# A change to a kernel

A Trainium2 kernel in raw Bass. Each change is traced through the code before it is run; then its result is given, and at the end why.

## The inputs

From the reference program:

~~~python
kernel_name = 'mk_xattn_seq_d4_seqx_r4_8c0454'
~~~

The reference program's inputs, by name, type and shape:

~~~text
x: float32 [32, 256, 256]
ctx_1024: float32 [32, 120, 256]
mask_SxS_ik1: int32 [256, 256]
mask_BxSxS2_bk1: bool [32, 256, 120]
L0_xattn_ln1_g: float32 [256]
L0_xattn_ln1_b: float32 [256]
L0_xattn_ln2_g: float32 [256]
L0_xattn_ln2_b: float32 [256]
L0_xattn_W_attn: float32 [256, 768]
L0_xattn_b_attn: float32 [768]
L0_xattn_W_aproj: float32 [256, 256]
L0_xattn_b_aproj: float32 [256]
L0_xattn_Wq: float32 [256, 256]
L0_xattn_bq: float32 [256]
L0_xattn_Wk: float32 [256, 256]
L0_xattn_bk: float32 [256]
L0_xattn_Wv: float32 [256, 256]
L0_xattn_bv: float32 [256]
L0_xattn_Wcproj: float32 [256, 256]
L0_xattn_bcproj: float32 [256]
L0_xattn_W_fc: float32 [256, 1024]
L0_xattn_b_fc: float32 [1024]
L0_xattn_W_mproj: float32 [1024, 256]
L0_xattn_b_mproj: float32 [256]
L1_xattn_q_w: float32 [256, 256]
L1_xattn_q_b: float32 [256]
L1_xattn_k_w: float32 [256, 256]
L1_xattn_k_b: float32 [256]
L1_xattn_v_w: float32 [256, 256]
L1_xattn_v_b: float32 [256]
L1_xattn_o_w: float32 [256, 256]
L1_xattn_o_b: float32 [256]
L1_xattn_cq_w: float32 [256, 256]
L1_xattn_cq_b: float32 [256]
L1_xattn_ck_w: float32 [256, 256]
L1_xattn_ck_b: float32 [256]
L1_xattn_cv_w: float32 [256, 256]
L1_xattn_cv_b: float32 [256]
L1_xattn_co_w: float32 [256, 256]
L1_xattn_co_b: float32 [256]
L1_xattn_lin1_w: float32 [256, 1024]
L1_xattn_lin1_b: float32 [1024]
L1_xattn_lin2_w: float32 [1024, 256]
L1_xattn_lin2_b: float32 [256]
L1_xattn_ln1_g: float32 [256]
L1_xattn_ln1_b: float32 [256]
L1_xattn_ln2_g: float32 [256]
L1_xattn_ln2_b: float32 [256]
L1_xattn_ln3_g: float32 [256]
L1_xattn_ln3_b: float32 [256]
L2_xattn_wq: float32 [256, 256]
L2_xattn_wk: float32 [256, 256]
L2_xattn_wv: float32 [256, 256]
L2_xattn_wo: float32 [256, 256]
L2_xattn_gamma: float32 [256]
L2_xattn_beta: float32 [256]
L3_xattn_w_q: float32 [256, 1024]
L3_xattn_w_k: float32 [256, 1024]
L3_xattn_w_v: float32 [256, 1024]
L3_xattn_w_fc: float32 [1024, 256]
L3_xattn_ln_gamma: float32 [256]
L3_xattn_ln_beta: float32 [256]
~~~

## The kernel

This version passes the check below. Parts that the changes do not touch are left out, as marked.

~~~python
from contextlib import ExitStack
import concourse.bass as bass
from concourse import mybir
ALU = mybir.AluOpType
ACT = mybir.ActivationFunctionType
AX_X = mybir.AxisListType.X
F32 = mybir.dt.float32
BF16 = mybir.dt.bfloat16
U8 = mybir.dt.uint8
I32 = mybir.dt.int32
P = 128
NB, T, C = 32, 256, 256
S2 = 120
H = 16
D = C // H
D3 = 64
FF = 4 * C
QT = T // P
FT = C // P
PAIR = 2
TURNS = NB // PAIR
HG = 4
G = H // HG
FT3 = H * D3 // P
PARTS = 3
Q_SLOTS = (0, 0, 0, 1, 2, 1)
K_SLOTS = (2, 1, 0, 0, 0, 1)
SLOTS = len(Q_SLOTS)
KS = SLOTS * D
BIG = 2.0 ** 100
GELU_A = 0.044715
GELU_C = (2.0 / 3.141592653589793) ** 0.5
def slots_of(part, slots):
    at = [n for n, x in enumerate(slots) if x == part]
    return slice(at[0], at[-1] + 1, at[1] - at[0] if len(at) > 1 else 1)
def stack_place(h):
    return h % (H // FT) * FT + h // (H // FT)
class Att:
    def __init__(self, key, kind, q, k, v, o, bias="", masked=False, d=D, res="xb", v_bias=None, after=None):
        self.key, self.kind, self.masked, self.d, self.res = key, kind, masked, d, res
        self.q, self.k, self.v, self.o = q, k, v, o
        self.v_bias = v_bias
        self.after = after
        self.cross = kind == "cross"
        self.nk = S2 if self.cross else T
        self.scale = float(d) ** -0.5
    def max_jobs(self):
        jobs = []
        for t in range(QT):
            nk = P if self.kind == "causal" and t == 0 else self.nk
            n = 4 if nk <= P else 2
            for h in range(0, H, n):
                jobs.append((t, list(range(h, h + n)), nk))
        return jobs
    def exp_units(self):
        n = 2 if self.cross else 1
        return [list(range(h, h + n)) for h in range(0, H, n)]
# ... lines 58 to 85 left out
TIMES = {
# ... lines 87 to 95 left out
TAKES = {
# ... lines 97 to 102 left out
LAG = {"denominators": 1200, "normalise3": 3000, "negate_max": 1300, "project_out": 100}
# ... lines 104 to 107 left out
    def start(s):
        (kind, _, key, _, j), _ = left[s][0]
        at = max([usable[s].get(x, 0) for x in TAKES.get(kind, ())] + [0]) + LAG.get(kind, 0)
        if kind == "probs_v":
            at = max(at, usable[s].get(("scores_exp", j), 0))
        if TIMES[kind][0]:
            at = max(at, pe, banks[TIMES[kind][1]][0] if kind != "probs_v" else 0)
        return at
    while left[0] or left[1]:
        s = min((s for s in range(PAIR) if left[s]), key=lambda s: (start(s), -len(left[s])))
        at = start(s)
        step = left[s].pop(0)
        kind, j = step[0][0], step[0][4]
        on_pe, engine, on_engine, then = TIMES[kind]
# ... lines 122 to 134 left out
    def __init__(self, sem, signals, step=1):
        self.sem, self.step = sem, step
        self.tags = [tag for tag, _, _ in signals]
        self.at = {tag: i for i, tag in enumerate(self.tags)}
        self.place = {tag: place for tag, place, _ in signals}
        self.late = [late for _, _, late in signals]
        self.per_turn = step * len(signals)
        self.start = 1 + step * sum(self.late)
        assert len(self.at) == len(signals)
    def same_turn(self, tag):
        return self.place[tag] <= Here.place
    def after(self, turn, tag):
        i = self.at[tag] + 1
        if Here.mode == "first":
            return self.start + (self.step * (i - sum(self.late[:i])) if self.same_turn(tag) else 0)
        if Here.mode == "last" and self.same_turn(tag):
            return 1 + turn * self.per_turn + self.step * sum(self.late[:i])
        return turn * self.per_turn + (1 + self.step * i - (0 if self.same_turn(tag) else self.per_turn))
    def before(self, turn):
        return self.start if Here.mode == "first" else 1 + turn * self.per_turn
def step_signals(u, act):
    kind, s, key, a, j = u
    t = (kind, s, key, j)
    sig = {}
    if kind in ("context", "norm", "turn", "project_q", "project_k", "project_q3", "project_k3", "scores_exp", "ff_in"):
        sig["a"] = [t]
    if kind in ("project_v", "project_v3", "scores_max", "negate_max", "denominators", "normalise", "normalise3", "project_out",
                "ff_out", "mask"):
        sig["d"] = [t]
    if kind == "probs_v":
        heads = a.exp_units()[j]
        per = 8 if a.d == D else 4
        if (heads[-1] + 1) % per == 0:
            sig["o"] = [(kind, s, key, heads[-1] // per)]
        if a.d != D and heads[-1] == H - 1:
            sig["den"] = [t]
    if kind == "stats":
        sig["moments"] = sig["rstd"] = [t]
    if kind == "norm":
        sig["xhat"] = [t]
    if kind in ("norm", "turn", "final") and a.get("xb"):
        sig["xb"] = [t]
    if kind == "final":
        sig["xhat"] = [t]
    if kind in ("project_q", "project_k"):
        sig["hi"] = sig["mid"] = sig["rest"] = sig["lo"] = [t]
    if kind == "negate_max":
        sig["negmax"] = [t]
    if kind == "store":
        sig["store"] = [t]
    links = {"stats": 1, "negate_max": 4, "ff_in": 1 if act == "gelu" else 0}.get(kind, 0)
    sig["dve_step"] = [t + (n,) for n in range(links)]
    scaled = kind in ("norm", "final") and a.get("xb") and a["xb"][0] == "scale"
    sig["pool_step"] = [t] if kind == "stats" or scaled else []
    if kind == "mask":
        sig["mask"] = [t]
    if kind == "ff_mid" and act == "gelu":
        sig["tanh"] = [t]
        sig["ff"] = [t]
    if kind == "ff_in" and act == "gelu":
        sig["poly"] = [t]
    return sig
def run_pass(nc, name, streams, res, act):
    late_from = res["late_from"]
    cut = [u[0] + u[2] for u in streams[1]].index(late_from)
    woven = weave([(u, False) for u in streams[0]],
                  [(u, True) for u in streams[1][cut:]] + [(u, False) for u in streams[1][:cut]])
    units = [u for u, _ in woven]
    late = [x for _, x in woven]
    def steps(mode):
        Here.mode = mode
        for Here.place, u in enumerate(units):
            if mode == "middle" or (mode == "last") == late[Here.place]:
                yield u
    order = {k: [] for k in ("store", "dve_step", "pool_step", "a", "d", "o", "den", "moments", "rstd", "xhat", "xb", "hi", "mid", "rest", "lo", "negmax",
                             "mask", "tanh", "ff", "poly")}
    for place, u in enumerate(units):
        for k, tags in step_signals(u, act).items():
            order[k] += [(tag, place, late[place]) for tag in tags]
    width = 512
    with ExitStack() as ctx:
        def sb(n, shape, dt=F32):
            return ctx.enter_context(nc.sbuf_tensor(f"{name}_{n}", shape, dt))
        def two(n, shape, dt=F32):
            return [sb(f"{n}{s}", shape, dt) for s in range(PAIR)]
        def sem(n):
            return ctx.enter_context(nc.semaphore(f"{name}_{n}"))
        wide = res["wide"]
        x_in = two("x_in", [P, QT, C])
        c_in = two("c_in", [S2, C])
        xb = two("xb", [P, QT, C])
# ... lines 226 to 239 left out
        moments = two("moments", [P, QT, 6])
        meanvar = two("meanvar", [P, QT, 2])
        veps = two("veps", [P, QT])
        rstd = two("rstd", [P, QT])
        rden = two("rden", [P, T])
# ... lines 245 to 254 left out
        ot_n = two("ot_n", [P, G, T])
        qs = [qstack[s][:, :].bitcast(BF16).rearrange("p (h t) -> p h t", h=H) for s in range(PAIR)]
        ks = [{nk: kstack[s][:, 0:H * nk].rearrange("p (h t) -> p h t", h=H) for nk in ([S2] if wide else [S2, T])}
              for s in range(PAIR)]
        def part_cols(s, i, part, nt):
            return parts[s][:, i, part, 0:FT * nt].rearrange("p (f t) -> p f t", f=FT)
        ffh = [qstack[s][:, :].rearrange("p (f t) -> p f t", f=8) for s in range(PAIR)]
        q3 = ffh
        if not wide:
            g32 = [kstack[s][:, :].bitcast(F32).rearrange("p (c x f t) -> p c x f t", c=2, x=2, f=2) for s in range(PAIR)]
        na = 2 if wide else 3
        bank_a = [ctx.enter_context(nc.psum_tensor(f"{name}_bank_a{i}", [P, 512], F32)) for i in range(na)]
        bank_d = [ctx.enter_context(nc.psum_tensor(f"{name}_bank_d{i}", [P, 512], F32)) for i in range(2)]
        bank_o = [ctx.enter_context(nc.psum_tensor(f"{name}_bank_o{i}", [P, 512], F32)) for i in range(3)]
        bank_den = ctx.enter_context(nc.psum_tensor(f"{name}_bank_den", [P, 512], F32)) if wide else None
        rings = {"a": bank_a, "d": bank_d, "o": bank_o, "den": [bank_den]}
        def counts(n, key, step=1):
            return Count(sem(n), order[key], step)
        full = {r: counts(f"{r}_full", r) for r in rings}
        done = {r: counts(f"{r}_done", r) for r in rings}
        a_full, d_full, o_full, den_full = full.values()
        a_done, d_done, o_done, den_done = done.values()
        moments_ready = counts("moments_ready", "moments")
        rstd_ready = counts("rstd_ready", "rstd")
        xhat_ready = counts("xhat_ready", "xhat")
        xb_ready = counts("xb_ready", "xb")
        hi_ready = counts("hi_ready", "hi")
        rest_ready = counts("rest_ready", "rest")
        mid_ready = counts("mid_ready", "mid")
        lo_ready = counts("lo_ready", "lo")
        negmax_ready = counts("negmax_ready", "negmax")
        mask_ready = counts("mask_ready", "mask")
        tanh_ready = counts("tanh_ready", "tanh")
        poly_ready = counts("poly_ready", "poly")
        ff_ready = counts("ff_ready", "ff")
        stacks, spilled = {}, {}
        for s in range(PAIR):
            for w in ("project_q", "project_k"):
                stacks[w, s] = Count(sem(f"stack_{w[-1]}{s}"), [x for x in order["hi"] if x[0][:2] == (w, s)], 16)
                spilled[w, s] = Count(sem(f"spilled_{w[-1]}{s}"), [x for x in order["hi"] if x[0][:2] == (w, s)], 16 * PARTS)
        loaded, per_load = [sem(f"loaded{s}") for s in range(PAIR)], 16 * res["loads"]
        stored = [Count(sem(f"stored{s}"), [x for x in order["store"] if x[0][1] == s], 16) for s in range(PAIR)]
        setup_dma, setup_v, setup_g, settled = sem("setup_dma"), sem("setup_v"), sem("setup_g"), sem("settled")
        dve_step, pool_step = counts("dve_step", "dve_step"), counts("pool_step", "pool_step")
# ... lines 299 to 301 left out
            def __init__(self):
                self.last = {}
            def new(self, count, tag=None):
                if tag is not None and Here.mode == "first" and not count.same_turn(tag):
                    return False
                at = -1 if tag is None else count.at[tag] - (0 if count.same_turn(tag) else len(count.tags))
                if self.last.get(id(count), -1 << 20) >= at:
                    return False
                self.last[id(count)] = at
                return True
        def settle(eng):
            eng.sem_inc(settled, 1)
        def slot_of(r, tag):
            return rings[r][full[r].at[tag] % len(rings[r])]
        @block.sync
        def _(sp):
            w = Seen()
            def load(turn, s):
                sp.dma_start(x_in[s][:, :, :], res["x"](turn, s)).then_inc(loaded[s], 16)
                sp.dma_start(c_in[s][:, :], res["ctx"](turn, s)).then_inc(loaded[s], 16)
                if wide:
                    sp.dma_start(m_in[s][:, :, :], res["mask"](turn, s)).then_inc(loaded[s], 16)
# ... lines 324 to 336 left out
            def body(turn, mode, prefetch=True):
                w.last = {}
                for kind, s, key, a, j in steps(mode):
                    tag = (kind, s, key, j)
                    if kind in ("project_q", "project_k"):
# ... lines 342 to 344 left out
                        if done_before.at[tag]:
                            if w.new(done_before, done_before.tags[done_before.at[tag] - 1]):
                                sp.wait_ge(done_before.sem, done_before.after(turn, done_before.tags[done_before.at[tag] - 1]))
                                sp.sem_inc(settled, 1)
                        else:
# ... lines 350 to 378 left out
                    if kind == "store":
                        if res["final_ln"]:
                            sp.wait_ge(xb_ready.sem, xb_ready.after(turn, ("final", s, "ln3", 0)))
                        else:
                            sp.wait_ge(d_done.sem, d_done.after(turn, ("ff_out", s, "ff", 0)))
                        sp.sem_inc(settled, 1)
                        sp.dma_start(res["out"](turn - 1 if late[Here.place] else turn, s), (xb if wide or res["final_ln"] else xn)[s][:, :, :])\
# ... lines 386 to 397 left out
            def link(ins):
                k[0] += 1
                ins.then_inc(setup_g, 1)
# ... lines 401 to 467 left out
        def _(act_e):
# ... lines 469 to 471 left out
            def affine(out, in_, scale, bias):
                return nc.scalar.activation(out, in_, ACT.Identity, scale=scale, bias=bias)
            def body(turn, mode):
                w.last = {}
                for kind, s, key, a, j in steps(mode):
# ... lines 477 to 510 left out
                    elif kind == "project_k3":
                        for odd in range(2):
                            r = slice(64 * odd, 64 * odd + 64)
                            ins = nc.scalar.activation(kmask3[s][r, 8 * j + odd:8 * j + 8:2, :],
                                                       bank[r, 0:4 * S2].rearrange("p (f t) -> p f t", f=4), ACT.Copy)
                        ins.then_inc(a_done.sem, 1)
                    elif kind == "scores_exp":
                        if a.cross:
# ... lines 519 to 521 left out
                        nc.scalar.activation(probs[s][0:rows, j % 3, 0:n], bank[0:rows, 0:n], ACT.Exp,
                                                              scale=a.scale).then_inc(a_done.sem, 1)
                    elif kind == "probs_v":
                        heads = a.exp_units()[j]
                        per = 8 if a.d == D else 4
                        if (heads[-1] + 1) % per == 0:
                            n = heads[-1] // per
                            ot = (kind, s, key, n)
                            if w.new(o_full, ot):
                                act_e.wait_ge(o_full.sem, o_full.after(turn, ot))
                            nc.scalar.activation(ot_raw[s][:, 512 * n:512 * n + 512],
                                                                  slot_of("o", ot)[:, :], ACT.Copy).then_inc(o_done.sem, 1)
                    elif kind == "ff_in":
                        for f in range(2):
# ... lines 536 to 539 left out
                            else:
# ... lines 541 to 544 left out
                                ins = nc.scalar.activation(g32[s][:, j % 2, 1, f, :], src, ACT.Square, bias=b)
                        ins.then_inc(a_done.sem, 1)
                    elif kind == "ff_mid" and act == "gelu":
                        if w.new(poly_ready, ("ff_in", s, key, j)):
# ... lines 549 to 556 left out
        def _(dve):
# ... lines 558 to 567 left out
            def body(turn, mode):
                w.last = {}
                for kind, s, key, a, j in steps(mode):
                    tag = (kind, s, key, j)
                    if kind == "stats":
# ... lines 573 to 575 left out
                        for t in range(QT):
                            ins = v.bn_stats(moments[s][:, t, :], x[:, t, :])
                        ins.then_inc(dve_step.sem, 1)
                        dve.wait_ge(dve_step.sem, dve_step.after(turn, tag + (0,)))
                        settle(dve)
                        for t in range(QT):
# ... lines 582 to 593 left out
                    elif kind == "mask":
# ... lines 595 to 597 left out
                        if w.new(d_full, tag):
                            dve.wait_ge(d_full.sem, d_full.after(turn, tag))
                        v.tensor_copy(m_cols[s][:, :], slot_of("d", tag)[0:S2, 0:T // 2].bitcast(BF16)).then_inc(d_done.sem, 1)
                    elif kind in ("project_q", "project_k"):
                        i = 0 if kind == "project_q" else 1
# ... lines 603 to 605 left out
                        if w.new(a_done, tag):
                            dve.wait_ge(a_done.sem, a_done.after(turn, tag))
                        v.tensor_copy(pt[0], x32).then_inc(hi_ready.sem, 1)
                        if w.new(hi_ready, tag):
# ... lines 610 to 614 left out
                    elif kind == "project_v":
                        if w.new(d_full, tag):
                            dve.wait_ge(d_full.sem, d_full.after(turn, tag))
                        bank = slot_of("d", tag)
                        kt, rows = (1, S2) if a.cross else (QT, P)
# ... lines 620 to 623 left out
                        else:
                            for t in range(kt):
                                ins = v.tensor_tensor(dst[:, t], src[:, t],
                                                      a.v_bias[0:rows, :].rearrange("p (h d) -> p h d", d=D), ALU.add)
                        ins.then_inc(d_done.sem, 1)
                    elif kind == "project_v3":
                        if w.new(d_full, tag):
                            dve.wait_ge(d_full.sem, d_full.after(turn, tag))
                        v.tensor_copy(v3[s][:, 512 * j:512 * j + 512], slot_of("d", tag)[0:S2, :]).then_inc(d_done.sem, 1)
                    elif kind == "scores_max":
                        t, heads, nk = a.max_jobs()[j]
                        if w.new(d_full, tag):
                            dve.wait_ge(d_full.sem, d_full.after(turn, tag))
                        bank = slot_of("d", tag)
                        v.tensor_reduce(mx[s][:, t, heads[0]:heads[-1] + 1],
                                                         bank[:, 0:len(heads) * nk].rearrange("p (h k) -> p h k", k=nk),
                                                         AX_X, ALU.max).then_inc(d_done.sem, 1)
                    elif kind == "negate_max":
                        lim = 2.0 ** 90 if a.masked == "each" else 3.0e38
                        if w.new(d_done, ("scores_max", s, key, len(a.max_jobs()) - 1)):
                            dve.wait_ge(d_done.sem, d_done.after(turn, ("scores_max", s, key, len(a.max_jobs()) - 1)))
                        pt = nm_parts[s]
                        v.tensor_scalar(nmf[s][:, :, :], mx[s][:, :, :], -1.0, lim, ALU.mult, ALU.min).then_inc(dve_step.sem, 1)
                        dve.wait_ge(dve_step.sem, dve_step.after(turn, tag + (0,)))
                        v.tensor_copy(pt[:, :, 0, :], nmf[s][:, :, :]).then_inc(dve_step.sem, 1)
                        dve.wait_ge(dve_step.sem, dve_step.after(turn, tag + (1,)))
                        v.tensor_tensor(nmf[s][:, :, :], nmf[s][:, :, :], pt[:, :, 0, :], ALU.subtract).then_inc(dve_step.sem, 1)
                        dve.wait_ge(dve_step.sem, dve_step.after(turn, tag + (2,)))
                        v.tensor_copy(pt[:, :, 1, :], nmf[s][:, :, :]).then_inc(dve_step.sem, 1)
                        dve.wait_ge(dve_step.sem, dve_step.after(turn, tag + (3,)))
                        v.tensor_tensor(pt[:, :, 2, :], nmf[s][:, :, :], pt[:, :, 1, :], ALU.subtract).then_inc(negmax_ready.sem, 1)
                        if w.new(d_full, tag):
                            dve.wait_ge(d_full.sem, d_full.after(turn, tag))
                        v.tensor_copy(nm_t[s][0:PARTS * H, :],
                                                       slot_of("d", tag)[0:PARTS * H, 0:T // 2].bitcast(BF16)).then_inc(d_done.sem, 1)
                    elif kind == "probs_v":
                        if tag in den_full.at:
                            if w.new(den_full, tag):
                                dve.wait_ge(den_full.sem, den_full.after(turn, tag))
                            v.reciprocal(rden[s][0:H, :], bank_den[0:H, 0:T]).then_inc(den_done.sem, 1)
                    elif kind == "denominators":
                        if w.new(d_full, tag):
                            dve.wait_ge(d_full.sem, d_full.after(turn, tag))
                        v.reciprocal(rden[s][:, :], slot_of("d", tag)[:, 0:T]).then_inc(d_done.sem, 1)
                    elif kind == "normalise":
                        if w.new(o_done, ("probs_v", s, key, j)):
                            dve.wait_ge(o_done.sem, o_done.after(turn, ("probs_v", s, key, j)))
                        if w.new(d_full, tag):
                            dve.wait_ge(d_full.sem, d_full.after(turn, tag))
                        v.tensor_tensor(ot_n[s][:, 2 * j:2 * j + 2, :], otr[s][:, 2 * j:2 * j + 2, :],
                                        slot_of("d", tag)[:, :].rearrange("p (g t) -> p g t", g=2),
                                        ALU.mult).then_inc(d_done.sem, 1)
                    elif kind == "normalise3":
                        if w.new(o_done, ("probs_v", s, key, j)):
                            dve.wait_ge(o_done.sem, o_done.after(turn, ("probs_v", s, key, j)))
                        if w.new(d_full, tag):
                            dve.wait_ge(d_full.sem, d_full.after(turn, tag))
                        v.tensor_tensor(ot_n3[s][:, 2 * j:2 * j + 2, :],
                                                         ot_raw[s][:, 512 * j:512 * j + 512].rearrange("p (g t) -> p g t", g=2),
                                                         slot_of("d", tag)[:, :].rearrange("p (g t) -> p g t", g=2),
                                                         ALU.mult).then_inc(d_done.sem, 1)
                    elif kind in ("project_out", "ff_out"):
                        if w.new(d_full, tag):
                            dve.wait_ge(d_full.sem, d_full.after(turn, tag))
                        bank = slot_of("d", tag)[:, :].rearrange("p (t c) -> p t c", t=QT)
                        half = kind == "ff_out" and act == "gelu"
                        if kind == "project_out" and a.res == "x_in":
                            other = x_in[s]
                        else:
                            other = xb[s]
                            if w.new(xb_ready, res["xb_for"][s, kind, key]):
                                dve.wait_ge(xb_ready.sem, xb_ready.after(turn, res["xb_for"][s, kind, key]))
                        if not (wide or res["final_ln"]):
                            if w.new(stored[s], stored[s].tags[0]):
# ... lines 698 to 700 left out
                        else:
                            ins = v.tensor_tensor(xn[s][:, :, :], bank, other[:, :, :], ALU.add)
                        ins.then_inc(d_done.sem, 1)
                        if w.new(d_done, tag):
                            dve.wait_ge(d_done.sem, d_done.after(turn, tag))
                    elif kind == "ff_in" and act == "gelu":
                        if w.new(a_done, tag):
                            dve.wait_ge(a_done.sem, a_done.after(turn, tag))
                        x, sq = g32[s][:, j % 2, 0], g32[s][:, j % 2, 1]
                        v.tensor_scalar(sq, sq, GELU_A, 1.0, ALU.mult, ALU.add).then_inc(dve_step.sem, 1)
                        dve.wait_ge(dve_step.sem, dve_step.after(turn, tag + (0,)))
                        v.tensor_tensor(sq, sq, x, ALU.mult).then_inc(poly_ready.sem, 1)
                    elif kind == "ff_mid" and act == "gelu":
# ... lines 714 to 722 left out
        def _(pe):
# ... lines 724 to 729 left out
            def mm(out, lhsT, rhs, first):
                return nc.tensor.matmul(out, lhsT, rhs, start=first, stop=True, skip_group_check=True)
            def body(turn, mode):
                w.last = {}
                def take(r, tag):
                    n = full[r].at[tag]
                    if n < len(rings[r]):
                        if w.new(done[r]):
                            pe.wait_ge(done[r].sem, done[r].before(turn))
                    else:
                        if w.new(done[r], full[r].tags[n - len(rings[r])]):
                            pe.wait_ge(done[r].sem, done[r].after(turn, full[r].tags[n - len(rings[r])]))
                    return slot_of(r, tag)
                for kind, s, key, a, j in steps(mode):
                    tag = (kind, s, key, j)
                    if kind == "context":
                        pe.wait_ge(loaded[s], per_load * turn + per_load)
                        bank = take("a", tag)
                        for f in range(FT):
                            ins = nc.tensor.transpose(bank[:, f * S2:(f + 1) * S2], c_in[s][:, f * P:(f + 1) * P],
                                                      ident[0:S2, 0:S2])
                        ins.then_inc(a_full.sem, 1)
                    elif kind in ("norm", "turn"):
                        if kind == "norm":
# ... lines 754 to 760 left out
                        for f in range(FT):
                            for t in range(QT):
                                ins = nc.tensor.transpose(bank[:, f * T + t * P:f * T + (t + 1) * P],
                                                          x[:, t, f * P:(f + 1) * P], ident[:, :])
                        ins.then_inc(a_full.sem, 1)
                    elif kind == "mask":
                        if w.new(mask_ready, tag):
                            pe.wait_ge(mask_ready.sem, mask_ready.after(turn, tag))
                        bank = take("d", tag)
                        for t in range(QT):
                            ins = nc.tensor.transpose(bank[0:S2, t * P // 2:(t + 1) * P // 2].bitcast(BF16),
                                                      m_rows[s][:, t, :], identb[:, :])
                        ins.then_inc(d_full.sem, 1)
                    elif kind in ("project_q", "project_k", "project_q3", "project_k3", "ff_in"):
                        if kind == "ff_in":
# ... lines 776 to 783 left out
                        if w.new(a_done, (xt[0], s) + xt[1:]):
                            pe.wait_ge(a_done.sem, a_done.after(turn, (xt[0], s) + xt[1:]))
                        bank = take("a", tag)
                        for m, f in enumerate(range(*fs)):
                            for c in range(FT):
                                ins = mm(bank[:, m * nt:(m + 1) * nt], wt[:, c, f * P:(f + 1) * P], x[:, c, 0:nt], c == 0)
                        ins.then_inc(a_full.sem, 1)
                    elif kind in ("project_v", "project_v3"):
                        xt = a.v[2]
                        if w.new(a_done, (xt[0], s) + xt[1:]):
                            pe.wait_ge(a_done.sem, a_done.after(turn, (xt[0], s) + xt[1:]))
                        bank = take("d", tag)
                        if kind == "project_v3":
                            for c in range(FT):
                                ins = mm(bank[0:S2, :], ct[s][:, c, :], a.v[0][:, c, 512 * j:512 * j + 512], c == 0)
                        else:
                            kt, rows = (1, S2) if a.cross else (QT, P)
                            x = (ct if a.cross else ht)[s]
                            for t in range(kt):
                                for c in range(FT):
                                    ins = mm(bank[0:rows, t * C:(t + 1) * C], x[:, c, t * rows:(t + 1) * rows],
                                             a.v[0][:, c, :], c == 0)
                        ins.then_inc(d_full.sem, 1)
                    elif kind == "scores_max":
                        t, heads, nk = a.max_jobs()[j]
# ... lines 809 to 813 left out
                        elif j == 0:
                            if w.new(a_done, ("project_k3", s, key, FT3 // 4 - 1)):
                                pe.wait_ge(a_done.sem, a_done.after(turn, ("project_k3", s, key, FT3 // 4 - 1)))
                            if w.new(a_done, ("project_q3", s, key, FT3 // 2 - 1)):
                                pe.wait_ge(a_done.sem, a_done.after(turn, ("project_q3", s, key, FT3 // 2 - 1)))
                        bank = take("d", tag)
                        if a.d == D:
# ... lines 821 to 835 left out
                        elif a.masked == "each":
# ... lines 837 to 839 left out
                            ins = mm(whole, identb[:, :], m_rows[s][:, t, None, :].broadcast_to((P, n, nk)), False)
                        ins.then_inc(d_full.sem, 1)
                    elif kind == "negate_max":
                        if w.new(negmax_ready, tag):
# ... lines 844 to 846 left out
                        for t in range(QT):
                            ins = nc.tensor.transpose(bank[0:PARTS * H, t * P // 2:(t + 1) * P // 2].bitcast(BF16),
                                                      nm_parts[s][:, t, :, :].rearrange("p a h -> p (a h)"), identb[:, :])
                        ins.then_inc(d_full.sem, 1)
                    elif kind == "scores_exp":
                        if j == 0:
                            if w.new(d_done, ("negate_max", s, key, 0)):
                                pe.wait_ge(d_done.sem, d_done.after(turn, ("negate_max", s, key, 0)))
                            if a.masked == "each":
                                if w.new(d_done, ("mask", s, "mask", 0)):
                                    pe.wait_ge(d_done.sem, d_done.after(turn, ("mask", s, "mask", 0)))
                        bank = take("a", tag)
                        heads = a.exp_units()[j]
# ... lines 860 to 871 left out
                        else:
# ... lines 873 to 880 left out
                            else:
# ... lines 882 to 885 left out
                                if a.masked == "all":
                                    ins = mm(bank[:, :], identb[:, :], res["mask_cols"][:, :, :].rearrange("p k t -> p (k t)"),
                                             False)
                        ins.then_inc(a_full.sem, 1)
                    elif kind == "probs_v":
                        heads = a.exp_units()[j]
                        if w.new(a_done, ("scores_exp", s, key, j)):
                            pe.wait_ge(a_done.sem, a_done.after(turn, ("scores_exp", s, key, j)))
                        if j == 0:
                            vt = "project_v" if a.d == D else "project_v3"
                            if w.new(d_done, (vt, s, key, 0 if a.d == D else 1)):
                                pe.wait_ge(d_done.sem, d_done.after(turn, (vt, s, key, 0 if a.d == D else 1)))
                        for n, h in enumerate(heads):
                            pr = probs[s][:, j % 3, :]
                            if a.d == D:
# ... lines 901 to 905 left out
                                if a.cross:
                                    ins = mm(out, v_aug[s][0:S2, 0, h, :], pr[0:S2, n * T:(n + 1) * T], True)
                                elif a.kind == "causal":
                                    mm(out, v_aug[s][:, 0, h, :], pr[:, 0:T], True)
                                    ins = mm(out[:, P:T], v_aug[s][:, 1, h, :], pr[:, T:T + P], False)
                                else:
                                    for t in range(QT):
                                        ins = mm(out, v_aug[s][:, t, h, :], pr[:, t * T:(t + 1) * T], t == 0)
                                if h % 8 == 7:
                                    ins.then_inc(o_full.sem, 1)
                            else:
                                ot = (kind, s, key, h // 4)
                                if h % 4 == 0:
                                    take("o", ot)
                                if h == 0:
                                    take("den", (kind, s, key, H // 2 - 1))
                                mm(bank_den[0:32, 0:T], res["onehot"][0:S2, 31 - h:63 - h], pr[0:S2, n * T:(n + 1) * T],
                                   h == 0) if h < H - 1 else mm(bank_den[0:32, 0:T], res["onehot"][0:S2, 31 - h:63 - h],
                                          pr[0:S2, n * T:(n + 1) * T], False).then_inc(den_full.sem, 1)
                                half = (h // 2) % 2
                                out = slot_of("o", ot)[64 * (h % 2):64 * (h % 2) + 64, half * T:(half + 1) * T]
                                ins = mm(out, v3[s][:, h * D3:(h + 1) * D3], pr[0:S2, n * T:(n + 1) * T], True)
                                if h % 4 == 3:
                                    ins.then_inc(o_full.sem, 1)
                    elif kind == "denominators":
                        if w.new(o_done, ("probs_v", s, key, 1)):
                            pe.wait_ge(o_done.sem, o_done.after(turn, ("probs_v", s, key, 1)))
                        bank = take("d", tag)
                        for n in range(G):
                            ins = mm(bank[32 * n:32 * n + 32, 0:T], sel_gather[:, :], otr[s][:, n, :], True)
                        ins.then_inc(d_full.sem, 1)
                    elif kind == "normalise":
                        if w.new(d_done, ("denominators", s, key, 0)):
                            pe.wait_ge(d_done.sem, d_done.after(turn, ("denominators", s, key, 0)))
                        bank = take("d", tag)
                        for n in range(2):
                            ins = mm(bank[:, n * T:(n + 1) * T], sel_head[:, 2 * j + n, :], rden[s][:, :], n == 0)
                        ins.then_inc(d_full.sem, 1)
                    elif kind == "normalise3":
                        if j == 0:
                            if w.new(den_done, ("probs_v", s, key, H // 2 - 1)):
                                pe.wait_ge(den_done.sem, den_done.after(turn, ("probs_v", s, key, H // 2 - 1)))
                        bank = take("d", tag)
                        for n in range(2):
                            ins = mm(bank[:, n * T:(n + 1) * T], res["sel_pair"][:, 2 * j + n, :], rden[s][0:H, :], n == 0)
                        ins.then_inc(d_full.sem, 1)
                    elif kind in ("project_out", "ff_out"):
                        if kind == "ff_out":
                            wt, x, n = a["w"], ffh[s], 8
                            if act == "gelu":
                                if w.new(ff_ready, ("ff_mid", s, key, 3)):
                                    pe.wait_ge(ff_ready.sem, ff_ready.after(turn, ("ff_mid", s, key, 3)))
                            else:
                                if w.new(a_done, ("ff_in", s, key, 3)):
                                    pe.wait_ge(a_done.sem, a_done.after(turn, ("ff_in", s, key, 3)))
                        else:
                            wt, n = a.o, (G if a.d == D else FT3)
                            x = ot_n[s] if a.d == D else ot_n3[s]
                            if w.new(d_done, (("normalise", s, key, 1) if a.d == D else ("normalise3", s, key, 3))):
                                pe.wait_ge(d_done.sem, d_done.after(turn, (("normalise", s, key, 1) if a.d == D else ("normalise3", s, key, 3))))
                        bank = take("d", tag)
                        for t in range(QT):
                            for c in range(n):
                                ins = mm(bank[:, t * C:(t + 1) * C], x[:, c, t * P:(t + 1) * P], wt[:, c, :], c == 0)
                        ins.then_inc(d_full.sem, 1)
            body(0, "first")
            with pe.Fori(1, TURNS) as turn:
                body(turn, "middle")
            body(TURNS, "last")
def build(nc, ins, out):
    x1 = nc.dram_tensor("between_0_1", (NB, T, C), F32).ap()
    x2 = nc.dram_tensor("between_1_2", (NB, T, C), F32).ap()
    scratch = nc.dram_tensor("parts", (PAIR, 2, SLOTS, P, FT * T), BF16).ap()
    def rows(t, turn, s):
        v = t.rearrange("(i s) (q p) c -> i s p q c", s=PAIR, p=P)
        return v[turn, s]
    def context(turn, s):
        return ins["ctx_1024"].rearrange("(i s) t c -> i s t c", s=PAIR)[turn, s]
    def common(ctx, name, want):
        def sb(n, shape, dt=F32):
            return ctx.enter_context(nc.sbuf_tensor(f"{name}_{n}", shape, dt))
        r = {"scratch": scratch, "zero": [], "weight_loads": [], "sums": [], "sb": sb, "name": name}
        r["ident"] = sb("ident", [P, P])
        r["identb"] = sb("identb", [P, P], BF16)
        r["sel"] = sb("sel", [P, H, P], BF16)
        r["sel_gather"], r["sel_head"] = sb("sel_gather", [P, 32]), sb("sel_head", [P, G, P])
        r["half"] = sb("half", [P, QT])
        r["zero"].append((r["half"][:, :], -0.5))
        return r
    def weight(r, n, src, width=None):
        k, m = src.shape
        t = r["sb"](n, [P, k // P, m])
        r["weight_loads"].append((t[:, :, :], src.rearrange("(c p) n -> p c n", p=P)))
        return t
    def padded(r, n, src):
        t = r["sb"](n, [P, G, C])
        v = src.rearrange("(g j d) n -> j d g n", j=HG, d=D)
        for j in range(HG):
            r["weight_loads"].append((t[32 * j:32 * j + D, :, :], v[j]))
        r["padded"].append(t)
        return t
    def column(r, n, src):
        k = src.shape[0] // P
        t = r["sb"](n, [P, k])
        r["weight_loads"].append((t[:, :], src.rearrange("(c p) -> p c", p=P)))
        return t
    def spread(r, n, src):
        t = r["sb"](n, [P, C])
        r["weight_loads"].append((t[:, :], src.partition_broadcast(P)))
        return t
    def prepare(r, name):
        with ExitStack() as c:
            zeroed = c.enter_context(nc.semaphore(f"{name}_zeroed"))
            made = c.enter_context(nc.semaphore(f"{name}_made"))
            block = c.enter_context(nc.Block())
            @block.gpsimd
            def _(g):
# ... lines 1023 to 1028 left out
                def select(v, op, fill, base, pattern, mult):
                    nonlocal k
                    nc.gpsimd.affine_select(out=v, in_=v, compare_op=op, fill=fill, base=base, pattern=pattern,
                                            channel_multiplier=mult).then_inc(made, 1)
                    k += 1
                    g.wait_ge(made, k)
# ... lines 1035 to 1045 left out
                if "onehot" in r:
                    nc.gpsimd.memset(r["onehot"][:, 31:32], 1.0).then_inc(made, 1)
                    k += 1
                    select(r["sel_pair"][:, :, :].rearrange("p a (b d) -> p a b d", b=2), ALU.not_equal, 1.0, 0,
                           [[-2, FT3], [-1, 2], [0, D3]], 1)
                g.wait_ge(made, k)
    def xb_tags(streams):
        last, found = {}, {}
        for s in range(PAIR):
            for kind, _, key, a, j in streams[s]:
                if kind in ("norm", "turn", "final") and a.get("xb"):
                    last[s] = (kind, s, key, j)
                if kind in ("project_out", "ff_out"):
                    found[s, kind, key] = last.get(s)
        return found
    with ExitStack() as ctx:
# ... lines 1062 to 1079 left out
        streams = []
# ... lines 1081 to 1088 left out
            u += att_units(s, own, other) + [("stats", s, "ln1", n1, 0), ("norm", s, "ln1", n1, 0)]
            u += att_units(s, other) + [("stats", s, "ln2", n2, 0), ("norm", s, "ln2", n2, 0)]
            f = dict(w=w_fc, b=b_fc, x_tag=("norm", "ln2", 0))
            for j in range(5):
                if j < 4:
                    u.append(("ff_in", s, "ff", f, j))
                if j:
                    u.append(("ff_mid", s, "ff", f, j - 1))
            u += [("ff_out", s, "ff", dict(w=w_mp), 0), ("store", s, "x", None, 0)]
            streams.append(u)
        r.update(wide=False, loads=2, final_ln=False, x=lambda t, s: rows(ins["x"], t, s), ctx=context,
                 out=lambda t, s: rows(x1, t, s), prefetch_at=("project_v", "own"), n_setup=len(r["weight_loads"]),
                 x_readers=lambda s, c: [(c["xhat"], ("norm", s, "ln0", 0)), (c["xb"], ("norm", s, "ln0", 0)),
                                         (c["a"], ("context", s, "ctx", 0))],
                 n_setup_g=len(r["zero"]) + 3 * PAIR, n_setup_v=0, dve_setup=lambda v: [],
                 xb_for=xb_tags(streams), late_from="statsln2")
        run_pass(nc, "l0", streams, r, "gelu")
    with ExitStack() as ctx:
        r = common(ctx, "l1", None)
        r["padded"], sb = [], r["sb"]
        r["selectors"] = []
        i = {k[len("L1_xattn_"):]: v for k, v in ins.items() if k.startswith("L1_")}
        wt = {n: weight(r, n, i[n + "_w"]) for n in ("q", "k", "v", "cq", "ck", "cv")}
        w_o, w_co = padded(r, "w_o", i["o_w"]), padded(r, "w_co", i["co_w"])
        w_1, w_2 = weight(r, "w_1", i["lin1_w"]), weight(r, "w_2", i["lin2_w"])
        col = {n: column(r, "c_" + n, i[n]) for n in ("q_b", "k_b", "cq_b", "ck_b", "lin1_b", "ln1_g", "ln1_b", "ln2_g", "ln2_b")}
        spr = {n: spread(r, "s_" + n, i[n]) for n in ("v_b", "cv_b", "o_b", "co_b", "lin2_b", "ln1_g", "ln1_b", "ln2_g",
                                                      "ln2_b", "ln3_g", "ln3_b")}
        r["sums"] = [(spr["ln1_b"][:, :], spr["ln1_b"][:, :], spr["co_b"][:, :]),
                     (spr["ln2_b"][:, :], spr["ln2_b"][:, :], spr["lin2_b"][:, :])]
        mask_i, mask_j = sb("mask_i", [P, QT, T], I32), sb("mask_j", [P, QT, T], I32)
# ... lines 1120 to 1124 left out
        def masks(v):
            return [v.tensor_scalar(r["mask_rows"][:, :, :], mask_i[:, :, :], 0.0, -BIG, ALU.not_equal, ALU.mult),
                    v.tensor_scalar(r["mask_cols"][:, :, :], mask_j[:, :, :], 0.0, -BIG, ALU.not_equal, ALU.mult)]
        streams = []
# ... lines 1129 to 1144 left out
        r.update(wide=False, loads=2, final_ln=True, x=lambda t, s: rows(x1, t, s), ctx=context,
                 out=lambda t, s: rows(x2, t, s), prefetch_at=("project_v", "own"), n_setup=len(r["weight_loads"]),
                 x_readers=lambda s, c: [(c["xb"], ("turn", s, "in", 0)), (c["a"], ("turn", s, "in", 0)),
                                         (c["a"], ("context", s, "ctx", 0))],
                 n_setup_g=len(r["zero"]) + 3 * PAIR + 2, n_setup_v=2, dve_setup=masks,
                 xb_for=xb_tags(streams), late_from="ff_inff")
        run_pass(nc, "l1", streams, r, "relu")
    with ExitStack() as ctx:
        r = common(ctx, "l2", None)
        r["padded"], sb = [], r["sb"]
        r["onehot"], r["sel_pair"] = sb("onehot", [P, 63]), sb("sel_pair", [H, FT3, P])
# ... lines 1156 to 1164 left out
        streams = []
# ... lines 1166 to 1168 left out
                     res="x_in")
            a3 = Att("three", "cross", (w3["q"], None, h1), (w3["k"], None, c), (w3["v"], None, c), w3["fc"], d=D3)
            n2 = dict(src="xn", eps=1e-5, g=g2, b=b2, xb=("scale", None, g2s, b2s))
            n3 = dict(src="xn", eps=1e-6, xb=("scale", None, g3s, b3s))
            u = [("context", s, "ctx", None, 0), ("turn", s, "in", {}, 0), ("mask", s, "mask", None, 0)]
            u += att_units(s, a2, a3) + [("stats", s, "ln2", n2, 0), ("norm", s, "ln2", n2, 0)]
            u += att_units(s, a3) + [("stats", s, "ln3", n3, 0), ("final", s, "ln3", n3, 0), ("store", s, "x", None, 0)]
            streams.append(u)
        mask = ins["mask_BxSxS2_bk1"].rearrange("(i s) (q p) k -> i s p q k", s=PAIR, p=P)
        r.update(wide=True, loads=3, final_ln=True, x=lambda t, s: rows(x2, t, s), ctx=context,
                 mask=lambda t, s: mask[t, s], out=lambda t, s: rows(out, t, s), prefetch_at=("project_out", "two"),
                 n_setup=len(r["weight_loads"]),
                 x_readers=lambda s, c: [(c["d"], ("project_out", s, "two", 0)), (c["a"], ("turn", s, "in", 0)),
                                         (c["a"], ("context", s, "ctx", 0)), (c["mask"], ("mask", s, "mask", 0))],
                 n_setup_g=len(r["zero"]) + 4 * PAIR, n_setup_v=0, dve_setup=lambda v: [],
                 xb_for=xb_tags(streams), late_from="negate_maxthree")
        run_pass(nc, "l2", streams, r, None)
def kernel(**inputs):
    import numpy as _np
    import concourse.bacc as _bacc
    from concourse import mybir as _mybir
    from concourse.bass_utils import run_bass_kernel_spmd as _run
    nc = _bacc.Bacc("TRN2", target_bir_lowering=False, num_devices=1)
    arrays, aps = {}, {}
    inputs["mask_by_key"] = _np.asarray(inputs["mask_SxS_ik1"]).T
    for part, name in enumerate(("q0", "k0")):
        inputs[f"L0_xattn_{name}"] = _np.asarray(inputs["L0_xattn_W_attn"])[:, part * C:(part + 1) * C]
        inputs[f"L0_xattn_b{name}"] = _np.asarray(inputs["L0_xattn_b_attn"])[part * C:(part + 1) * C]
    for name in ("L0_xattn_q0", "L0_xattn_k0", "L0_xattn_bq0", "L0_xattn_bk0", "L0_xattn_Wq", "L0_xattn_Wk", "L0_xattn_bq",
                 "L0_xattn_bk", "L1_xattn_q_w", "L1_xattn_k_w", "L1_xattn_cq_w", "L1_xattn_ck_w", "L1_xattn_q_b",
                 "L1_xattn_k_b", "L1_xattn_cq_b", "L1_xattn_ck_b", "L2_xattn_wq", "L2_xattn_wk"):
        a = _np.asarray(inputs[name])
        inputs[name] = a.reshape(*a.shape[:-1], FT, H // FT, D).swapaxes(-1, -2).reshape(a.shape)
    for name, a in inputs.items():
        a = _np.ascontiguousarray(a)
        arrays[f"in_{name}"] = a
        aps[name] = nc.dram_tensor(f"in_{name}", a.shape, _mybir.dt.from_np(a.dtype), kind="ExternalInput").ap()
    out = nc.dram_tensor("out_0", (NB, T, C), F32, kind="ExternalOutput").ap()
    build(nc, aps, out)
    r = _run(nc, [arrays], core_ids=[0])
    return r.results[0]["out_0"]
~~~

## The check

Each version is built for the chip and then run in the instruction-level simulator with its race detector on. The run must end, and the outputs must be finite and agree with the reference within bounds. A version can fail by a data race, a semaphore race, a deadlock, NaN or inf, wrong values, a read of memory that it has not written, or a refusal by the build. The simulator fills memory that was never written with NaN and refuses most reads of bytes that still belong to an earlier tile.

## Change 1, to the kernel above

~~~diff
--- before.py
+++ after.py
@@ -1101,7 +1101,7 @@
                  x_readers=lambda s, c: [(c["xhat"], ("norm", s, "ln0", 0)), (c["xb"], ("norm", s, "ln0", 0)),
                                          (c["a"], ("context", s, "ctx", 0))],
                  n_setup_g=len(r["zero"]) + 3 * PAIR, n_setup_v=0, dve_setup=lambda v: [],
-                 xb_for=xb_tags(streams), late_from="statsln2")
+                 xb_for=xb_tags(streams), late_from="ff_inff")
         run_pass(nc, "l0", streams, r, "gelu")
     with ExitStack() as ctx:
         r = common(ctx, "l1", None)
@@ -1181,7 +1181,7 @@
                  x_readers=lambda s, c: [(c["d"], ("project_out", s, "two", 0)), (c["a"], ("turn", s, "in", 0)),
                                          (c["a"], ("context", s, "ctx", 0)), (c["mask"], ("mask", s, "mask", 0))],
                  n_setup_g=len(r["zero"]) + 4 * PAIR, n_setup_v=0, dve_setup=lambda v: [],
-                 xb_for=xb_tags(streams), late_from="negate_maxthree")
+                 xb_for=xb_tags(streams), late_from="project_outthree")
         run_pass(nc, "l2", streams, r, None)
 def kernel(**inputs):
     import numpy as _np
~~~

### Trace

1. Hunk by hunk.
   - Hunk 1 (l0): `late_from` goes from `"statsln2"` to `"ff_inff"`. The stats and norm of ln2 of stream 1 leave the late set. This touches the orders of moments, rstd, xhat, xb, a, dve_step and pool_step, and the weave.
   - Hunk 2 (l2): `late_from` goes from `"negate_maxthree"` to `"project_outthree"`. The rest of attention three before its projection leaves the late set. This touches the a, d, o, den, negmax and dve_step orders and the same PSUM rings.
   - No tensor, shape or bank count changes.

2. Do the new strings name a unit? `cut = [u[0] + u[2] for u in streams[1]].index(late_from)`. In l0, `u.append(("ff_in", s, "ff", f, j))` gives "ff_inff", first hit j = 0. In l2, `a3 = Att("three", ...)` goes through `att_units`, which is left out. The branch `kind in ("project_out", "ff_out")` and the reader tag `("project_out", s, "two", 0)` show that an attention has such a unit under its key. The index is found on what is printed.

3. What order does each engine walk? `streams[1][cut:]` (late) comes before `streams[1][:cut]`. For stream 1, the tail of turn t-1 still precedes the head of turn t, so its program order is the same rotation as before. Buffers indexed `[s]` keep their order of writers and readers within a stream. Only the crossing with stream 0 moves. The body of `weave` is partly left out, but it pops each stream from the front.

4. Trip 0, mode "first": late units are skipped and counts begin at `self.start = 1 + step * sum(late)`. For l2 `den` there are two tags, one per stream. Stream 1's tag used to be late; now `sum(late)` is 0 and start is 1. If stream 0's tag is at index 0, `take` waits for `before(0)` = 1. Index 1 waits for `after(0, tags[0])` = 1 + 1 = 2, which `den_done` reaches on the reciprocal. Were the order reversed, the same numbers would apply. The code that raises a semaphore to start is left out.

5. Middle trip, turn 5, `den`: per_turn = 2, and the first user waits for 1 + 10 = 11, the count after five full turns. The second waits for 12. The reader of rden waits through `normalise3` on `den_done.after(turn, ...)`, which is 12 or 13 by index. Bank reuse is closed by `take("den", ...)`.

6. The o ring in l2: attention two gives 2 tags and three gives 4 per stream, 12 in all over 3 banks. Tags 0 to 2 wait for all of the previous turn, and tag n from 3 waits for tag n-3. The slot comes from `full[r].at[tag] % len(rings[r])`, so a permuted order renumbers writer and reader alike. The a and d rings use the same rule.

7. Do values that now cross the turn boundary have the right wait? l0: late `ff_out` reads xb[1] of norm ln2. The norm's place is now above `Here.place`, so `same_turn` is false and `after` gives turn*per_turn + 1 + i - per_turn, the last turn's norm. `ff_in` waits in the same way on `a_done` of ("norm",1,"ln2",0). In `Seen.new` the index loses `len(count.tags)`, so a wait is dropped only where a later one was seen.

8. l2: late `project_out` waits for `d_done` of ("normalise3",1,"three",3), also from the previous turn, and xb through `xb_for`. Could ot_n3[1] be overwritten first? The next normalise3 of stream 1 on DVE waits for `d_full` from a PE instruction issued after that project_out. The Trainium skill states that matmuls start and complete in program order, so this closes. The definition of ot_n3 is left out.

9. Last trip, turn 128 (TURNS = 256/2, but NB = 32 applies). Corrected: TURNS = 32/2 = 16, so turn 16. Only late units run. In l2 the first late project_out with n below 2 waits for `before(16)` = 1 + 16*per_turn. With n above that, `sum(self.late[:i])` counts late predecessors only, so no wait asks for a skipped increment. den, o and negmax have no late tag and no unit here.

10. Prefetch of x_in: l0 loads at project_v own and l2 at project_out two. The readers named in `x_readers` (norm ln0, context, turn, mask, project_out two) are early in both versions. Stream 1's stores stay late in both, and `turn - 1 if late[Here.place]` still addresses the right rows.

11. xn[1] in l2: final ln3 reads it, and project_out two writes it next turn. Both stay in the same late and early sets and in the same stream order. Does the hold depend on crossing order? No printed line shows such a dependence.

12. Deadlock: all engines iterate one `units` list, and each printed wait names an earlier place or the previous turn. No cycle appears. SBUF is unchanged.

13. Weighing: no fault was found. The riskiest access is the late `ff_out` or `project_out` reading data made in the previous turn, closed by `after` with `same_turn` false. The residual risk is an ordering in left-out lines that leaned on the old weave. The forecast is a pass.

Verdict before the run: it passes the check (chance of passing: 88 in 100).

### Result

The version failed with a data race.

~~~text
PsumBankConflict: PSUM bank conflict (core 0): DVE READ(l2_bank_den) and the earlier PE WRITE(l2_bank_den) both use PSUM bank 7, partitions 0-31, and nothing orders them: the earlier instruction is PE instruction #21873 and engine DVE is only synchronized with PE instructions through #21863.
Prior Instruction I-11032 :  PE Matmult out=[dt.float32@l2_bank_den_set:[[512, 32], [1, 256]]] in=[dt.float32@l2_probs1_set+1024:[[1536, 120], [1, 256]], dt.float32@l2_onehot_set+21:[[63, 120], [1, 32]]] start_tensor_calc=False stop_tensor_calc=True tile_size=(128, 32) tile_position=(0, 0) 
Current Instruction I-9871 : DVE Reciprocal wait:S[l2_den_full]>=2 out=[dt.float32@l2_rden0_set:[[256, 16], [1, 256]]] in=[dt.float32@l2_bank_den_set:[[512, 16], [1, 256]]]  update:S[l2_den_done]++1
~~~

## Trying a fix

The message puts a PE write for stream 1 (`l2_probs1`, `onehot` offset 21, so h = 10) against DVE's stream 0 reciprocal, which waits only for `l2_den_full` >= 2. One stream's sum stays open in `bank_den` from h = 0 to h = 15, over eight `probs_v` units, but its tag has the place of the last unit. Hunk 2 makes stream 1's attention three early, so both sums are likely woven together. When stream 1 opens before stream 0's tag, `same_turn` is false: `take` skips the wait on trip 0, and later asks for the last turn. Both sums then share bits and data too. Waiting for a reciprocal placed later could deadlock, and all eight banks are used. A repair needs separate storage: quadrant s of `bank_den` per stream, and a ring of two for the waits.

~~~diff
--- before.py
+++ after.py
@@ -268,5 +268,5 @@
         bank_o = [ctx.enter_context(nc.psum_tensor(f"{name}_bank_o{i}", [P, 512], F32)) for i in range(3)]
         bank_den = ctx.enter_context(nc.psum_tensor(f"{name}_bank_den", [P, 512], F32)) if wide else None
-        rings = {"a": bank_a, "d": bank_d, "o": bank_o, "den": [bank_den]}
+        rings = {"a": bank_a, "d": bank_d, "o": bank_o, "den": [bank_den, bank_den]}
         def counts(n, key, step=1):
             return Count(sem(n), order[key], step)
@@ -661,5 +661,5 @@
                             if w.new(den_full, tag):
                                 dve.wait_ge(den_full.sem, den_full.after(turn, tag))
-                            v.reciprocal(rden[s][0:H, :], bank_den[0:H, 0:T]).then_inc(den_done.sem, 1)
+                            v.reciprocal(rden[s][0:H, :], bank_den[32 * s:32 * s + H, 0:T]).then_inc(den_done.sem, 1)
                     elif kind == "denominators":
                         if w.new(d_full, tag):
@@ -920,6 +920,6 @@
                                 if h == 0:
                                     take("den", (kind, s, key, H // 2 - 1))
-                                mm(bank_den[0:32, 0:T], res["onehot"][0:S2, 31 - h:63 - h], pr[0:S2, n * T:(n + 1) * T],
-                                   h == 0) if h < H - 1 else mm(bank_den[0:32, 0:T], res["onehot"][0:S2, 31 - h:63 - h],
+                                mm(bank_den[32 * s:32 * s + 32, 0:T], res["onehot"][0:S2, 31 - h:63 - h], pr[0:S2, n * T:(n + 1) * T],
+                                   h == 0) if h < H - 1 else mm(bank_den[32 * s:32 * s + 32, 0:T], res["onehot"][0:S2, 31 - h:63 - h],
                                           pr[0:S2, n * T:(n + 1) * T], False).then_inc(den_full.sem, 1)
                                 half = (h // 2) % 2
~~~

Each stream now opens, clears and reads only its own 32 partitions. With two ring entries both tags take `before(turn)`, which covers both reciprocals of the previous turn, so no wait names a later place. PSUM stays at eight banks. The new risks are the reciprocal that reads partitions 32 to 47 and writes 0 to 15, and the o ring, whose groups span two or more units and may cross in the new weave. A pass is more likely than not. Chance of passing: 77 in 100.

The patched version passed the check.

The pass confirms that separate quadrants and a ring of two close the conflict, and that the shifted reciprocal builds; the patched version was not run on a chip. It cures the fault and gives up no part of the change. The first `take` of a turn still waits for both streams' earlier reciprocals, more than its own quadrant needs. "attention three early" is too wide: `project_out` stays late. The woven order was a guess at left-out lines of `weave`. The o ring also opens groups before their tags' places; this run passed it.

## Why change 1 failed

The order of the weave need not be guessed. Had stream 1's h = 0 unit come after stream 0's last, `take` would have waited for `den_done` 2, which the racing reciprocal itself raises. So it came before.

The rule comes from the code: `same_turn` compares the place of the other stream's tag, where that sum ends, with the place of the `take`, where this stream's sum begins. Before the change the cut kept stream 1's sum at the head of its list, away from stream 0's near its tail.

The Trainium skill's PSUM page says that a TensorE write and a VectorE read on one bank and quadrant at the same time collide, with error 1004 and mostly wrong data in the read. Even without such an overlap a chip would get wrong sums: the sum that opens second clears the written-bits of the first and overwrites its partial sum, and both then add into the same elements. It allows access to different quadrants of one bank at the same time.

The trace in hindsight. Step 5 went wrong: "Bank reuse is closed by `take("den", ...)`." It assumed that the other stream's tag lies at an earlier place when `take` runs. Step 4 assumed the same with "Index 1 waits for `after(0, tags[0])` = 1 + 1 = 2". For the same reason step 5's "The second waits for 12" is false: with `same_turn` false, `after` gives 5 * 2 + (1 + 1 - 2) = 10. Step 7's "a wait is dropped only where a later one was seen" is false too: in mode "first", `Seen.new` returns False for every tag that is not `same_turn`, and this is how the wait of stream 1 was lost on trip 0.

Step 3 noticed that the crossing with stream 0 moves but tested no resource shared by both streams. The new cut puts both sums near the tails of their lists. `weave` is partly omitted, but this exposure was visible in the printed `if h == 0: take("den", ...)` and the tag under `heads[-1] == H - 1`.

Step 12's "each printed wait names an earlier place or the previous turn" was itself the danger: the fall back to the previous turn left the current one unguarded. Step 13 placed the residual risk in left-out lines instead of here. The patched version makes the previous turn the right one to wait for, since each stream owns its quadrant.

To carry over. When a change moves the cut between interleaved streams, check every accumulator or buffer they share and hold over several units: compare the place where it is acquired with the place that defines its tag. If the other stream can start in between, a wait that falls back to the previous turn does not protect what is held in the current one.
